# A change to a kernel

A Trainium2 kernel in raw Bass. Each change is traced through the code before it is run; then its result is given, and at the end why.

## The inputs

From the reference program:

~~~python
kernel_name = 'mk_cond_seq_d2_seqx_r4_622d43'
~~~

The reference program's inputs, by name, type and shape:

~~~text
x: float32 [8, 256, 512]
itok_B_17_1546: int32 [8]
itok_B_1_2: int32 [8]
_lenS: int32 [8]
L0_cond_Wq: float32 [512, 512]
L0_cond_Wk: float32 [512, 512]
L0_cond_Wv: float32 [512, 512]
L0_cond_Wp: float32 [512, 512]
L0_cond_bp: float32 [512]
L0_cond_cW1: float32 [512, 2048]
L0_cond_cb1: float32 [2048]
L0_cond_cW2: float32 [2048, 512]
L0_cond_cb2: float32 [512]
L0_cond_mW1: float32 [1024, 2048]
L0_cond_mb1: float32 [2048]
L0_cond_mW2: float32 [2048, 512]
L0_cond_mb2: float32 [512]
L1_cond_W_down: float32 [3, 512, 256]
L1_cond_b_down: float32 [3, 256]
L1_cond_W_up: float32 [3, 256, 512]
L1_cond_b_up: float32 [3, 512]
L1_cond_ln_w: float32 [3, 512]
L1_cond_ln_b: float32 [3, 512]
~~~

## The kernel

This version passes the check below. Parts that the changes do not touch are left out, as marked.

~~~python
from contextlib import ExitStack
import concourse.bass as bass
from concourse import mybir
F32 = mybir.dt.float32
F32R = mybir.dt.float32r
I32 = mybir.dt.int32
ACT = mybir.ActivationFunctionType
ALU = mybir.AluOpType
AX_X = mybir.AxisListType.X
P = 128
LN_EPS = 1e-5
KB = 1024
def build(nc, x, codes, experts, Wq, Wk, Wv, Wp, bp, cW1, cb1, cW2, cb2, mW1, mb1, mW2, mb2,
          W_down, b_down, W_up, b_up, ln_w, ln_b, out):
    B, T, V = x.shape
    H = cW1.shape[1]
    E, _, BN = W_down.shape
    SEQ = 2
    TB = SEQ * T
    NB = B // SEQ
    NBAT = NB // 2
# ... lines 22 to 26 left out
    NQ = H // (2 * P)
    QB = 3 * NQ
    RB = 2 * NQ
    EW = KT * BN
    x_rows = x.rearrange("b t v -> (b t) v")
    out_rows = out.rearrange("b t v -> (b t) v")
    cw1 = cW1.rearrange("(k p) n -> p k n", p=P)
    mw1 = mW1.rearrange("(k p) n -> p k n", p=P)
    cw2 = cW2.rearrange("(c p) n -> p c n", p=P)
    mw2 = mW2.rearrange("(c p) n -> p c n", p=P)
    square = [w.rearrange("(k p) n -> p k n", p=P) for w in (Wq, Wk, Wv, Wp)]
    down_v = W_down.rearrange("e (k p) n -> p (e k) n", p=P)
    up_v = W_up.rearrange("e (k p) n -> p (e k) n", p=P)
    bdown_v = b_down.rearrange("e (m p) -> (e m) p", p=P)
    row_of = lambda a: a.rearrange("(o b) -> o b", o=1)
    ln_v = (ln_w, ln_b)
    bup_v = b_up.rearrange("e (k p) -> (e k) p", p=P)
# ... lines 44 to 49 stand in the diff
    for _, n in BIAS:
        offs.append(at_row)
        at_row += n // P
    NROW = at_row
    BP, CB1, CB2, MB1, MB2 = offs
    with ExitStack() as ctx:
        sb = lambda name, shape, dt=F32: ctx.enter_context(nc.sbuf_tensor(name, shape, dt))
        sem = lambda name: ctx.enter_context(nc.semaphore(name))
        arena = sb("arena", [P, 220 * 256])
        base = nc.sbuf_base - 220 * KB
        at = lambda name, off, shape, dt=F32: nc.alloc_sbuf_tensor_at(name, shape, dt, offset=base + off)
        X0, Y0, W1H, W1R, W2R, SB0, ACC0, R0, S0 = (k * KB for k in (0, 56, 112, 144, 152, 160, 184, 200, 216))
        ident = sb("ident", [P, P])
        bias = sb("bias", [P, NROW])
# ... lines 64 to 79 left out
        stat = sb("stat", [P, TT, 6])
        mv = sb("mv", [P, TT, 2])
        veps = sb("veps", [P, TT])
        rstd = sb("rstd", [P, TT])
        mhalf = sb("mhalf", [P, TT])
        ssum = sb("ssum", [P, 2 * TT])
        nmean = sb("nmean", [P, 2 * TT])
        ssq = sb("ssq", [P, 2 * TT])
        warm = sb("warm", [P, 1])
        ta_hi = at("ta_hi", X0, [P, 7, 2, TB], F32R)
        ta_lo = at("ta_lo", X0 + 28 * KB, [P, 7, 2, TB], F32R)
        tc_hi = at("tc_hi", Y0, [P, 7, 2, TB], F32R)
        tc_lo = at("tc_lo", Y0 + 28 * KB, [P, 7, 2, TB], F32R)
        hid_hi = [at(f"hid_hi{i}", o, [P, 2, 2, 2, TB], F32R) for i, o in enumerate((Y0, X0))]
# ... lines 94 to 101 stand in the diff
        w2_raw = at("w2_raw", W2R, [P, 2, 2, V])
        sbc = at("sbc", SB0, [P, 3, 4, TB])
        acc = at("acc", ACC0, [P, KT, 2 * TB])
        xf = at("xf", R0, [P, 2, KT, TB])
        xs = at("xs", W1H + 16 * KB, [P, 2, KT, TB])
        x_hi = at("x_hi", X0, [P, 2, KT, TB], F32R)
        x_lo = at("x_lo", X0 + 16 * KB, [P, 2, KT, TB], F32R)
        y_hi = [at(f"y_hi{i}", o, [P, KT, TB], F32R) for i, o in enumerate((X0 + 32 * KB, Y0 + 32 * KB))]
        y_lo = [at(f"y_lo{i}", o, [P, KT, TB], F32R) for i, o in enumerate((X0 + 40 * KB, Y0 + 40 * KB))]
        probs = at("probs", X0 + 48 * KB, [P, 2, TT, T])
        aw_hi = [at(f"aw_hi{i}", Y0 + o * KB, [P, KT * V], F32R) for i, o in enumerate((0, 16))]
        aw_lo = [at(f"aw_lo{i}", Y0 + o * KB, [P, KT * V], F32R) for i, o in enumerate((8, 24))]
        pT_hi = [at(f"pT_hi{i}", o, [P, SEQ, TS * T], F32R) for i, o in enumerate((Y0 + 48 * KB, SB0))]
        pT_lo = [at(f"pT_lo{i}", o, [P, SEQ, TS * T], F32R) for i, o in enumerate((Y0 + 52 * KB, SB0 + 4 * KB))]
        vv_hi = [at(f"vv_hi{i}", o, [P, TT, V], F32R) for i, o in enumerate((W1H, SB0 + 8 * KB))]
        vv_lo = [at(f"vv_lo{i}", o, [P, TT, V], F32R) for i, o in enumerate((W1H + 8 * KB, SB0 + 16 * KB))]
        ao = at("ao", ACC0, [P, 2, KT, TB])
        x_raw = at("x_raw", W2R, [P, TT, V])
        sjunk = at("sjunk", X0 + 24 * KB, [P, 5, 2, V])
        t_f = at("t_f", W2R, [P, 2, 2, TB])
        wq_raw = at("wq_raw", W1R, [P, KT, V])
        wk_raw = at("wk_raw", Y0 + 32 * KB, [P, KT, V])
        wv_raw = at("wv_raw", ACC0, [P, KT, V])
        wp_raw = at("wp_raw", ACC0 + 8 * KB, [P, KT, V])
        wt_hi = [at(f"wt_hi{i}", X0 + 16 * i * KB, [P, KT, V], F32R) for i in range(3)]
        wt_lo = [at(f"wt_lo{i}", X0 + (16 * i + 8) * KB, [P, KT, V], F32R) for i in range(3)]
        wp_hi = at("wp_hi", SB0, [P, KT, V], F32R)
        wp_lo = at("wp_lo", SB0 + 8 * KB, [P, KT, V], F32R)
        bias_rows = at("bias_rows", SB0 + 16 * KB, [P, P])
        e_raw = [at(f"e_raw{k}", o, [P, 2, EW]) for k, o in enumerate((W1R, W2R, X0 + 48 * KB))]
        pair = lambda name, off, shape, size: (at(name + "h", off, shape, F32R), at(name + "l", off + size * KB, shape, F32R))
        e_at = {o: pair(f"e{k}", o, [P, SEQ, EW], 8) for k, o in enumerate((SB0, R0, Y0, Y0 + 16 * KB))}
        e_dn = [e_at[o] for o in (SB0, SB0, R0, SB0)]
        e_up = [e_at[o] for o in (R0, R0, Y0, Y0 + 16 * KB)]
        xp = [pair(f"xp{k}", o, [P, KT, TB], 8) for k, o in enumerate((W1H, Y0, Y0 + 32 * KB, W1H))]
        h3 = [pair(f"h3{k}", o, [P, MT, TB], 4) for k, o in enumerate((X0 + 48 * KB, X0 + 32 * KB, W1H + 16 * KB,
                                                                      SB0 + 16 * KB))]
        gel = [at(f"gel{k}", o, [P, MT, TB]) for k, o in enumerate((S0, X0 + 40 * KB, W1H + 24 * KB, S0))]
        ln_p = [at(f"ln_p{k}", o, [P, SEQ, 2, V]) for k, o in enumerate((W2R, Y0, Y0 + 48 * KB, X0))]
        def z_tile(pp, t):
            return acc[:, t, pp * TB:(pp + 1) * TB]
        ps = [ctx.enter_context(nc.psum_tensor(f"bank{i}", [P, 512], F32)) for i in range(8)]
# ... lines 144 to 150 stand in the diff
        w2_in = [sem(f"w2_in{s}") for s in range(2)]
        e_in = [[sem(f"e_in{t}_{s}") for s in range(2)] for t in range(3)]
        pre_in = [sem(f"pre_in{s}") for s in range(3)]
        pre_out = [sem(f"pre_out{s}") for s in range(3)]
        ln_in = [sem(f"ln_in{s}") for s in range(2)]
        stored = [sem(f"stored{s}") for s in range(2)]
        wtr_mm, fold_mm, bias_mm, v_mm, s_mm, pT_mm, down_mm, up_mm, l2_mm = (sem(n) for n in (
            "wtr_mm", "fold_mm", "bias_mm", "v_mm", "s_mm", "pT_mm", "down_mm", "up_mm",
            "l2_mm"))
        tr_mm, y_mm, pv_mm, x_h, ao_done = ([sem(f"{n}{k}") for k in range(KT)] for n in ("tr_mm", "y_mm", "pv_mm", "x_h", "ao_done"))
        z_done = [sem(f"z_done{p}") for p in range(2)]
        p1_mm, p2_mm, p3_mm, p4_mm, p5_mm, p6_mm, p7_mm = (sem(f"p{i}_mm") for i in range(1, 8))
        wtr_hi, wp_h, fold_hi, y_h, v_h, pT_h, exp_done, w1_h1, w1_h2, w2_h, e_h, xp_h, h3_h, t_hi = (
            sem(n) for n in ("wtr_hi", "wp_h", "fold_hi", "y_h", "v_h", "pT_h", "exp_done", "w1_h1",
                             "w1_h2", "w2_h", "e_h", "xp_h", "h3_h", "t_hi"))
        wtr_lo, wp_l, fold_lo, x_l, y_l, v_l, pT_l, w1_l1, w1_l2, w2_l, e_l, xp_l, h3_l, t_lo = (
            sem(n) for n in ("wtr_lo", "wp_l", "fold_lo", "x_l", "y_l", "v_l", "pT_l", "w1_l1", "w1_l2", "w2_l",
                             "e_l", "xp_l", "h3_l", "t_lo"))
        s1_done, s2_done, s5_done, c11_done, c12_done, c22_done, c21_done = (sem(n) for n in (
            "s1_done", "s2_done", "s5_done", "c11_done", "c12_done", "c22_done", "c21_done"))
        g_done = {k: sem(f"g{k}_done") for k in ("11", "12", "22", "21")}
        hid_h = {k: sem(f"hid_h{k}") for k in ("11", "12", "22", "21")}
        hid_l = {k: sem(f"hid_l{k}") for k in ("11", "12", "22", "21")}
        s_step, t_step, evac, resid_done, clip_done = (sem(n) for n in (
            "s_step", "t_step", "evac", "resid_done", "clip_done"))
        consts, iotas, ident_ready, bias_ready, ids_step, ids_ready, cb_step = (sem(n) for n in (
            "consts", "iotas", "ident_ready", "bias_ready", "ids_step", "ids_ready", "cb_step"))
        max_done, nmax_done, rinv_done, probs_done = (sem(n) for n in (
            "max_done", "nmax_done", "rinv_done", "probs_done"))
        sum_done, nmean_done, ssq_done = sem("sum_done"), sem("nmean_done"), sem("ssq_done")
        st_done, ag_done, ve_done, rstd_done, z_cent = (sem(n) for n in (
            "st_done", "ag_done", "ve_done", "rstd_done", "z_cent"))
# ... lines 183 to 188 stand in the diff
        T_NO = {n: k for k, n in enumerate(T_ORDER)}
        W_NO = {n: k for k, n in enumerate(("A11", "A12", "S1", "S2", "A22", "S3", "S4"))}
        BANKS = ((4, 5, 3), (0, 1, 2))
        TR_BANK, Y_BANK, S_BANK, V_BANK = (0, 0, 0, 4), (4, 4, 4, 0), (0, 0, 0, 4), (4, 4, 0, 4)
        E_STAGE = ((0, 0, 0, 0, 0, 0, 0, 0), (0, 0, 1, 1, 2, 2, 0, 0))
        E_LANDS = ((1, 1, 2, 2, 3, 3, 4, 4), (5, 5, 1, 1, 1, 1, 6, 6))
        E_RANK = ((0, 1, 2, 3, 4, 5, 6, 7), (0, 1, 4, 5, 2, 3, 6, 7))
        TILE = {"11": (0, 0, 0), "12": (0, 1, 1), "22": (1, 1, 2), "21": (1, 0, 3)}
        def mm3(dst, w_h, w_l, a_h, a_l, start, stop, **kw):
            nc.tensor.matmul(dst, w_l, a_h, start=start, stop=False, **kw)
            nc.tensor.matmul(dst, w_h, a_h, start=False, stop=False, **kw)
            return nc.tensor.matmul(dst, w_h, a_l, start=False, stop=stop, **kw)
        raws = ((wq_raw, wq_in), (wk_raw, wk_in), (wv_raw, wv_in))
# ... lines 202 to 206 left out
        def pe_prologue(pe):
# ... lines 208 to 210 left out
            def weight_tile(c):
# ... lines 212 to 216 left out
                for k in range(KT):
                    last = nc.tensor.transpose(ps[4 + c % 4][:, k * P:(k + 1) * P], src[:, k, d * P:(d + 1) * P],
                                               ident[:, :])
                last.then_inc(wtr_mm, 1)
            def fold_scores(d):
                pe.wait_ge(wtr_lo, 2 * d + 2)
                for m in range(KT):
                    last = mm3(ps[m][:, :], wt_hi[0][:, d, m * P:(m + 1) * P], wt_lo[0][:, d, m * P:(m + 1) * P],
                               wt_hi[1][:, d, :], wt_lo[1][:, d, :], d == 0, d == KT - 1)
                    if d == KT - 1:
                        last.then_inc(fold_mm, 1)
            def fold_values(m):
                for k in range(KT):
# ... lines 230 to 232 left out
                    last = mm3(ps[4 + m][:, :], wt_hi[2][:, k, m * P:(m + 1) * P], wt_lo[2][:, k, m * P:(m + 1) * P],
                               wp_hi[:, k, :], wp_lo[:, k, :], k == 0, k == KT - 1)
                last.then_inc(fold_mm, 1)
# ... lines 236 to 255 left out
        def pe_tr(pe, n, tiles=range(4)):
            pe.wait_ge(x_in, 16 * (n + 1))
            for k in (3, 0, 1, 2) if n == 2 else tiles:
# ... lines 259 to 267 left out
                for t in range(TT):
                    last = nc.tensor.transpose(ps[TR_BANK[n] + k][:, t * P:(t + 1) * P],
                                               x_raw[:, t, k * P:(k + 1) * P], ident[:, :])
                last.then_inc(tr_mm[k], 1)
        def pe_y(pe, n):
# ... lines 273 to 278 left out
            for k in range(KT):
# ... lines 280 to 282 left out
                for j in (2, 3, 0, 1) if n == 3 else range(KT):
# ... lines 284 to 292 left out
                    last = mm3(ps[Y_BANK[n] + j][:, :], aw_hi[0][:, w], aw_lo[0][:, w], x_hi[:, i, k, :],
                               x_lo[:, i, k, :], k == 0, k == KT - 1)
                    if k == KT - 1:
                        last.then_inc(y_mm[j], 1)
        def pe_scores(pe, n):
            i = n % 2
            pe.wait_ge(y_l, 4 * n + 4)
            for t in range(TT):
# ... lines 301 to 305 left out
                elif n == 2:
                    pe.wait_ge(y_l, 12 + (2, 3, 0, 1).index(t) + 1)
# ... lines 308 to 312 left out
                for k in range(KT):
                    last = mm3(ps[S_BANK[n] + t][:, 0:T], y_hi[i][:, k, t * P:(t + 1) * P],
                               y_lo[i][:, k, t * P:(t + 1) * P], x_hi[:, i, k, seq], x_lo[:, i, k, seq],
                               k == 0, k == KT - 1)
                last.then_inc(s_mm, 1)
        def pe_values(pe, n):
# ... lines 319 to 324 left out
            for t in range(TT):
# ... lines 326 to 334 left out
                for k in range(KT):
                    last = mm3(ps[V_BANK[n] + t][:, :], x_hi[:, i, k, t * P:(t + 1) * P],
                               x_lo[:, i, k, t * P:(t + 1) * P], aw_hi[1][:, k * V:(k + 1) * V],
                               aw_lo[1][:, k * V:(k + 1) * V], k == 0, k == KT - 1)
                last.then_inc(v_mm, 1)
        def pe_probs_T(pe, n):
            i = n % 2
            for b in range(SEQ):
# ... lines 343 to 347 left out
                for u in range(TS):
                    for s in range(TS):
                        last = nc.tensor.transpose(ps[2 * i + b][:, u * T + s * P:u * T + (s + 1) * P],
                                                   probs[:, i, b * TS + s, u * P:(u + 1) * P], ident[:, :])
                last.then_inc(pT_mm, 1)
        def pe_attend(pe, n):
            i = n % 2
            bank0 = 0 if i else 4
            for b in range(SEQ):
                pe.wait_ge(pT_l, 2 * n + b + 1)
                for e in range(KT):
# ... lines 359 to 362 left out
                    for u in range(TS):
                        w = b * TS + u
                        last = mm3(ps[bank0 + e][:, b * T:(b + 1) * T], vv_hi[i][:, w, e * P:(e + 1) * P],
                                   vv_lo[i][:, w, e * P:(e + 1) * P], pT_hi[i][:, b, u * T:(u + 1) * T],
                                   pT_lo[i][:, b, u * T:(u + 1) * T], u == 0, u == TS - 1)
                    if b == SEQ - 1:
                        last.then_inc(pv_mm[e], 1)
# ... lines 370 to 391 left out
        def pe_down(pe, n, parts=(0, 1)):
# ... lines 393 to 395 left out
            for m in parts:
# ... lines 397 to 404 left out
                for s in range(SEQ):
                    pe.wait_ge(e_l, 8 * bb + E_RANK[bb][4 * pp + s] + 1)
                    for k in range(KT):
# ... lines 408 to 410 left out
                        last = mm3(ps[b0 + m][:, s * T:(s + 1) * T], d_hi[:, s, w], d_lo[:, s, w],
                                   p_hi[:, k, s * T:(s + 1) * T], p_lo[:, k, s * T:(s + 1) * T],
                                   k == 0, k == KT - 1)
                last.then_inc(down_mm, 1)
        def pe_up(pe, n):
# ... lines 416 to 436 left out
            for t in range(TT):
                s, tok = t // TS, slice(t * P, (t + 1) * P)
                pe.wait_ge(e_l, 8 * bb + E_RANK[bb][4 * pp + 2 + s] + 1)
                for m in range(MT):
                    w = slice(m * V, (m + 1) * V)
                    last = mm3(ps[b0 + t][:, :], t_hi3[:, m, tok], t_lo3[:, m, tok], u_hi[:, s, w],
                               u_lo[:, s, w], False, True, skip_group_check=True)
                last.then_inc(up_mm, 1)
        def pe_mlp(pe, b):
            def l1(i, bank, w, t, start):
                hi, lo = (tc_hi, tc_lo) if phase_of(i) == 2 else (ta_hi, ta_lo)
                which = phase_of(i) // 2
                if i in (0, 1, 2 * NQ, 2 * NQ + 1):
                    pe.wait_ge(t_lo, 14 * b + 7 * which + T_NO[t] + 1)
                for k in range(2):
                    last = mm3(ps[BANKS[i % 2][bank]][:, :], w1_hi[i % 2][:, W_NO[w], k, :],
                               w1_lo[i % 2][:, W_NO[w], k, :], hi[:, T_NO[t], k, :], lo[:, T_NO[t], k, :],
# ... lines 454 to 462 stand in the diff
                        pe.wait_ge(ao_done[0], 2 * b + 1 + i)
                    l1(i, 0, "A11", "B11", True).then_inc(p1_mm, 1)
                elif which == 2:
                    if i >= 2:
                        pe.wait_ge(c11_done, g - 1)
                    else:
# ... lines 469 to 475 stand in the diff
                        pe.wait_ge(ao_done[3 - i], 2 * b + 2)
                    l1(i, 2, "S1", "T1", True).then_inc(p5_mm, 1)
                else:
                    pe.wait_ge(s1_done, g + 1)
                    l1(i, 0, "S2", "T2", False).then_inc(p6_mm, 1)
# ... lines 481 to 487 stand in the diff
                    pe.wait_ge(c22_done, g + 1)
# ... lines 489 to 495 stand in the diff
                r = l2_of(b, i)
                reg, slot = phase_of(i) // 2, r % 2
                t, j = divmod(k, KT)
                if k == 0:
                    pe.wait_ge(w2_l, r + 1)
                    pe.wait_ge(hid_l["11"], r + 1)
                    pe.wait_ge(hid_l["21"], r + 1)
                elif k == KT:
                    pe.wait_ge(hid_l["12"], r + 1)
                    pe.wait_ge(hid_l["22"], r + 1)
                if 8 * (r - RB * b) + k >= 2:
                    pe.wait_ge(evac, 8 * r + k - 1)
                else:
                    pe.wait_ge(ao_done[2 + k], 2 * b + 1)
                for c in range(2):
                    w = slice(j * P, (j + 1) * P)
                    last = mm3(ps[6 + k % 2][:, :], w2_hi[reg][:, slot, c, w], w2_lo[reg][:, slot, c, w],
                               hid_hi[reg][:, slot, c, t, :], hid_lo[reg][:, slot, c, t, :], c == 0, c == 1)
                last.then_inc(l2_mm, 1)
# ... lines 515 to 517 left out
            for it in range(2, QB + 2):
                new, old, dn = it < QB, 2 <= it - 1 < QB, has_l2(it - 2)
                for step, which in enumerate((1, 2, 7, 5, 6, 4, 3)):
# ... lines 521 to 529 left out
                if dn:
                    l2(it - 2, 7)
        def pe_program(pe):
            pe_prologue(pe)
            for b in range(NBAT):
                pe_attention(pe, b)
                pe_mlp(pe, b)
            pe_down(pe, 2 * NBAT - 2)
            pe_down(pe, 2 * NBAT - 1)
            pe_up(pe, 2 * NBAT - 2)
            pe_up(pe, 2 * NBAT - 1)
        def act_copy(dst, src):
            return nc.scalar.activation(dst, src, ACT.Copy)
        def raw_blocks(i):
# ... lines 544 to 554 stand in the diff
                    for e in range(KT):
                        act.wait_ge(pv_mm[e], 2 * b + 1)
                elif b:
                    act.wait_ge(p3_mm, QB * b)
                    act.wait_ge(xd_out, 32 * b)
# ... lines 560 to 573 stand in the diff
            act.wait_ge(w2_in[r % 2], 16 * (r // 2) + 16)
            if r % RB >= 2:
                act.wait_ge(l2_mm, 8 * (r - 1))
            if i >= NQ:
                act.wait_ge(p3_mm, quad(b, 2 * NQ))
            act_copy(w2_hi[phase_of(i) // 2][:, r % 2, :, :], w2_raw[:, r % 2, :, :]).then_inc(w2_h, 1)
        def act_slot_free(act, b, i, key):
            j = i - 3
            if j < 0:
                return
            if phase_of(j) == 1:
                act.wait_ge(pre_out[j % 3], 16 * pre_count(b, j))
            else:
                act.wait_ge(hid_l[key], l2_of(b, j) + 1)
        def act_s(act, b, i, which):
            g = quad(b, i)
            landed, bank, tile, key, done = {1: (p1_mm, 0, 0, "11", s1_done), 2: (p6_mm, 0, 1, "12", s2_done),
# ... lines 591 to 605 left out
        def act_c21_copy(act, b, i):
            act_slot_free(act, b, i, "21")
            act.wait_ge(p4_mm, quad(b, i) + 1)
            act_copy(sbc[:, i % 3, 3, :], ps[BANKS[i % 2][0]][:, :]).then_inc(c21_done, 1)
        def act_gelu(act, b, i, key):
            g, r = quad(b, i), l2_of(b, i)
# ... lines 612 to 615 left out
            if key == "21" and phase_of(i) == 0:
                act_slot_free(act, b, i, key)
                act.wait_ge(p4_mm, g + 1)
                last = nc.scalar.activation(dst, ps[BANKS[i % 2][0]][:, :], ACT.Gelu, **kw)
                last.then_inc(c21_done, 1)
                act.wait_ge(c21_done, g + 1)
                return
            act.wait_ge({"11": c11_done, "12": c12_done, "22": c22_done, "21": c21_done}[key], g + 1)
            nc.scalar.activation(dst, dst, ACT.Gelu, **kw).then_inc(g_done[key], 1)
        def act_hid(act, b, i, key):
            r = l2_of(b, i)
            c, t, tile = TILE[key]
            reg = phase_of(i) // 2
            if key != "21" or reg:
                act.wait_ge(g_done[key], gelu_count(b, i, key))
            if r % NQ >= 2:
                act.wait_ge(l2_mm, 8 * (r - 2) + 4 + 4 * t)
            elif reg:
                act.wait_ge(p3_mm, quad(b, 2 * NQ))
# ... lines 635 to 641 stand in the diff
            1 for q in range(NQ, i + 1) if q % 3 == i % 3)
        def t_source(which, name):
            if which == 0:
                return ao[:, int(name[2]) - 1, 2 * (int(name[1]) - 1):2 * int(name[1]), :]
            tok = int(name[2]) - 1
            return acc[:, 2 * (int(name[1]) - 1):2 * int(name[1]), tok * TB:(tok + 1) * TB]
        T_SLOT = {"T1": 0, "T2": 1, "T3": 0, "T4": 1}
        T_STEP = {"T1": 1, "T2": 2, "T3": 3, "T4": 4}
        def t_value(which, name):
            return t_source(which, name) if name[0] == "B" else t_f[:, T_SLOT[name], :, :]
        def act_t(act, b, which, name):
            hi = tc_hi if which else ta_hi
            if name[0] == "T":
                act.wait_ge(t_step, 8 * b + 4 * which + T_STEP[name])
            elif which:
                act.wait_ge(evac, 8 * (RB * b + NQ))
# ... lines 658 to 670 left out
        def act_x_copy(act, n):
            for c, k in enumerate((3, 0, 1, 2) if n == 2 else range(KT)):
# ... lines 673 to 701 left out
        def act_expert_piece(act, bb, k):
            pp, part, s = k // 4, k // 2 % 2, k % 2
            n = 2 * bb + pp
            act.wait_ge(e_in[E_STAGE[bb][k]][s], 16 * E_LANDS[bb][k])
            if n == 0:
                if part:
# ... lines 708 to 711 left out
            elif n == 1:
                if part:
# ... lines 714 to 716 left out
            elif n == 2:
                if part:
                    act.wait_ge(p3_mm, QB * NBAT)
                else:
                    act.wait_ge(resid_done, 2 * NBAT)
            elif part:
                act.wait_ge(p3_mm, QB * NBAT)
# ... lines 724 to 726 left out
            dst = (e_up if part else e_dn)[n][0]
            act_copy(dst[:, s, :], e_raw[E_STAGE[bb][k]][:, s, :]).then_inc(e_h, 1)
        def act_xp(act, n):
            bb, pp = divmod(n, 2)
            for j in range(KT):
                act.wait_ge(clip_done, 4 * n + j + 1)
                if j == 0:
# ... lines 734 to 736 left out
                    else:
                        act.wait_ge(p3_mm, QB * (bb + 1))
                act_copy(xp[n][0][:, j, :], acc[:, j, pp * TB:(pp + 1) * TB]).then_inc(xp_h, 1)
        def act_up_bias(act, n):
            bb, pp = divmod(n, 2)
            for j in range(KT):
                act.wait_ge(xp_l, 4 * n + j + 1)
                for s in range(SEQ):
                    c0 = (2 * n + s) * KT + j
                    part = acc[:, j, pp * TB + s * T:pp * TB + (s + 1) * T]
                    last = nc.scalar.activation(part, part, ACT.Identity, bias=bu_all[:, c0:c0 + 1])
                last.then_inc(xb_done, 1)
        def act_down(act, n, parts=(0, 1)):
            bb, pp = divmod(n, 2)
            bank0 = (0, 4, 0, 2)[n]
            for m in parts:
                act.wait_ge(down_mm, 2 * n + m + 1)
                if m == 0:
                    if n == 0:
                        act.wait_ge(w1_l2, 2 * QB)
                    elif n == 1:
                        act.wait_ge(s_mm, 12)
                    elif n == 2:
                        act.wait_ge(p3_mm, QB * NBAT)
# ... lines 761 to 763 left out
                for s in range(SEQ):
# ... lines 765 to 768 left out
                    last = nc.scalar.activation(gel[n][:, m, cols], bank[:, cols], ACT.Gelu,
                                                bias=bd_all[:, c0:c0 + 1])
                last.then_inc(h3_h, 1)
        def act_mlp(act, b, tail):
            cms_t = {10: ("B11", "B21"), 11: ("T1", "B22"), 12: ("T2",), 13: ("T3",), 14: ("T4",)}
            for it in range(QB + 2):
# ... lines 775 to 779 left out
                flat, border = NQ + 2 <= it < 2 * NQ + 2, it == 2 * NQ + 1
# ... lines 781 to 792 left out
                if it in (2, 2 * NQ + 2):
# ... lines 794 to 798 left out
                if 0 < it < QB - 1 and not flat and it not in (2, 2 * NQ + 2):
# ... lines 800 to 836 left out
        def act_prologue(act):
            act.dma_start(exp_i[:, :], row_of(experts)).then_inc(experts_in, 16)
            for c, (i, d) in enumerate(T_SEQ):
# ... lines 840 to 847 left out
            for slot, bank0, tiles in ((0, 0, range(KT)), (1, 4, range(KT - 1))):
                act_tiles(act, fold_mm, slot * KT, bank0,
                          lambda k: aw_hi[slot][:, k * V:(k + 1) * V], fold_hi, tiles)
        def act_attention(act, b):
# ... lines 852 to 854 left out
            if b == 0:
                act_x_hi(act, n)
                act_tiles(act, fold_mm, KT, 4, lambda k: aw_hi[1][:, k * V:(k + 1) * V], fold_hi, (KT - 1,))
# ... lines 858 to 930 left out
        A_NO = {pt: c for c, pt in enumerate(A_STAT)}
        def act_stats(act):
            for c, (pp, t) in enumerate(A_STAT):
# ... lines 934 to 942 left out
        def act_program(act):
            act_prologue(act)
            for b in range(NBAT):
                act_attention(act, b)
                act_mlp(act, b, b + 1 < NBAT)
            act_expert_last(act)
        sub = lambda dst, a, hi: nc.vector.tensor_tensor(dst, a, hi.bitcast(F32), ALU.subtract)
        def dve_y(dve, n):
            for c, j in enumerate((2, 3, 0, 1) if n == 3 else range(KT)):
                dve.wait_ge(y_h, 4 * n + c + 1)
                sub(y_lo[n % 2][:, j, :], ps[Y_BANK[n] + j][:, :], y_hi[n % 2][:, j, :]).then_inc(y_l, 1)
        def dve_tiles(dve, hi_sem, n0, bank0, hi, lo, lo_sem, tiles=range(4)):
            for k in tiles:
# ... lines 956 to 968 stand in the diff
            nc.vector.tensor_tensor(sf[:, 1, :, :], sf[:, 0, :, :], a11, ALU.subtract).then_inc(s_step, 1)
# ... lines 970 to 976 stand in the diff
                if p < 2:
                    sub(w1_lo[i % 2][:, p, :, :], (a11, a12)[p], w1_hi[i % 2][:, p, :, :]).then_inc(w1_l1, 1)
                else:
# ... lines 980 to 986 stand in the diff
            sub(w1_lo[i % 2][:, 5:7, :, :], (s_g if i == 1 else s_f)[:, 2:4, :, :], w1_hi[i % 2][:, 5:7, :, :]).then_inc(w1_l2, 1)
        def dve_w2(dve, b, i):
            r = l2_of(b, i)
            reg = phase_of(i) // 2
            dve.wait_ge(w2_h, r + 1)
            sub(w2_lo[reg][:, r % 2, :, :], w2_raw[:, r % 2, :, :], w2_hi[reg][:, r % 2, :, :]).then_inc(w2_l, 1)
        def dve_s_pre(dve, b, i, which):
            g = quad(b, i)
            landed, bank, tile, done = {1: (p1_mm, 0, 0, s1_done), 2: (p6_mm, 0, 1, s2_done),
                                        5: (p5_mm, 2, 2, s5_done)}[which]
            if i < 2 * NQ + 3:
                dve.wait_ge({1: c11_done, 2: c12_done, 5: c22_done}[which], g - 2)
            else:
# ... lines 1000 to 1003 left out
        in_count = lambda b, i: sum(1 for q in range(2 * NQ + 3, QB) if q % 3 == i % 3) * b + sum(
            1 for q in range(2 * NQ + 3, i + 1) if q % 3 == i % 3)
        def dve_c21_pre(dve, b, i):
            dve.wait_ge(p4_mm, quad(b, i) + 1)
            if i < 2 * NQ + 3:
                dve.wait_ge(c21_done, quad(b, i) - 2)
            dst = sbc[:, i % 3, 3, :]
            nc.vector.tensor_tensor(dst, ps[BANKS[i % 2][0]][:, :], dst, ALU.add).then_inc(c21_done, 1)
        def dve_c(dve, b, i, key):
            g = quad(b, i)
            first, landed, bank, tile, done = {"11": (s1_done, p2_mm, 1, 0, c11_done),
                                               "22": (s5_done, p7_mm, 0, 2, c22_done),
                                               "12": (s2_done, p3_mm, 2, 1, c12_done)}[key]
# ... lines 1017 to 1027 left out
        def dve_evac(dve, b, i, k):
# ... lines 1029 to 1036 left out
            if r % RB == NQ and k == 0:
# ... lines 1038 to 1043 left out
        def dve_t_sum(dve, b, which, name):
# ... lines 1045 to 1047 left out
            if name == "T1":
                if which:
                    dve.wait_ge(evac, 8 * (RB * b + NQ))
                    dve.wait_ge(w2_l, RB * b + NQ)
# ... lines 1052 to 1072 left out
        def dve_resid(dve, b, t):
            if t == 0:
                dve.wait_ge(t_hi, 14 * b + 14)
                dve.wait_ge(t_lo, 14 * b + 14)
                if b:
                    dve.wait_ge(xr_in, 32 * b)
# ... lines 1079 to 1117 left out
        def dve_expert_piece(dve, bb, k):
            pp, part, s = k // 4, k // 2 % 2, k % 2
            hi, lo = (e_up if part else e_dn)[2 * bb + pp]
# ... lines 1121 to 1160 left out
        R_NO = {pt: 4 * NBAT - 3 + c + 1 for c, pt in enumerate(R_TILE)}
# ... lines 1162 to 1206 left out
        def dve_prologue(dve):
# ... lines 1208 to 1216 left out
            for c, (i, d) in enumerate(T_SEQ):
# ... lines 1218 to 1223 left out
            for slot, bank0, tiles in ((0, 0, range(KT)), (1, 4, (0, 1))):
                dve_tiles(dve, fold_hi, slot * KT, bank0, lambda k: aw_hi[slot][:, cols(k)],
                          lambda k: aw_lo[slot][:, cols(k)], fold_lo, tiles)
# ... lines 1227 to 1230 left out
            dve_tiles(dve, fold_hi, KT, 4, lambda k: aw_hi[1][:, cols(k)], lambda k: aw_lo[1][:, cols(k)], fold_lo, (2,))
# ... lines 1232 to 1243 left out
        def dve_attention(dve, b):
# ... lines 1245 to 1247 left out
            if b == 0:
                dve_x_lo(dve, n)
                dve_tiles(dve, fold_hi, KT, 4, lambda k: aw_hi[1][:, k * V:(k + 1) * V],
                          lambda k: aw_lo[1][:, k * V:(k + 1) * V], fold_lo, (KT - 1,))
# ... lines 1252 to 1307 left out
        def dve_mlp_flat(dve, b, it):
            third = it >= 2 * NQ
            if it == 2 * NQ + 1:
# ... lines 1311 to 1326 left out
            if it == NQ + 2:
                dve_evac(dve, b, NQ - 1, 7)
# ... lines 1329 to 1374 left out
        def dve_mlp(dve, b):
            for it in range(QB + 2):
# ... lines 1377 to 1379 left out
                if NQ + 2 <= it < 2 * NQ + 2:
# ... lines 1381 to 1389 left out
                first_down = it == 2 * NQ + 2
# ... lines 1391 to 1481 left out
        def pool_program(pool):
            nc.gpsimd.memset(ident[:, :], 0.0).then_inc(iotas, 1)
            nc.gpsimd.iota(feat_i[:, :], pattern=[[P, KT]], base=0, channel_multiplier=1).then_inc(iotas, 1)
            pool.wait_ge(iotas, 2)
            nc.gpsimd.affine_select(out=ident[:, :], in_=ident[:, :], compare_op=ALU.not_equal, fill=1.0, base=0,
                                    pattern=[[-1, P]], channel_multiplier=1).then_inc(ident_ready, 1)
            pool.wait_ge(consts, 1)
            halves = [slice(2 * h, 2 * h + 2) for h in range(2)]
            singles = [slice(t, t + 1) for t in range(TT)]
            for n in range(NB):
                last = (halves[0], singles[2], singles[3]) if n == NB - 2 else tuple(singles[t] for t in (0, 1, 3, 2))
                for c, part in enumerate(halves if n < NB - 2 else last):
                    pool.wait_ge(ve_done, (2 * n if n < NB - 1 else 2 * NB - 1) + c + 1)
# ... lines 1495 to 1502 stand in the diff
        def load_w2(sp, b, i):
            r = l2_of(b, i)
            src = mw2 if phase_of(i) else cw2
            c = 2 * chunk_of(i)
            sp.dma_start(w2_raw[:, r % 2, :, :], src[:, c:c + 2, :]).then_inc(w2_in[r % 2], 16)
        def load_x(sp, n):
            sp.dma_start(x_raw[:, :, :], x_rows[n * TB:(n + 1) * TB, :].rearrange("(t p) v -> p t v", p=P))\
                .then_inc(x_in, 16)
        def load_piece(sp, bb, k):
            pp, part, s = k // 4, k // 2 % 2, k % 2
            stage = E_STAGE[bb][k]
            e = expert_id(sp, 4 * bb + 2 * pp + s)
            if part:
                sp.dma_start(e_raw[stage][:, s, :].rearrange("p (k n) -> p k n", k=MT),
                             up_v[:, bass.ds(e * MT, MT), :]).then_inc(e_in[stage][s], 16)
            else:
                sp.dma_start(e_raw[stage][:, s, :].rearrange("p (k n) -> p k n", k=KT),
                             down_v[:, bass.ds(e * KT, KT), :]).then_inc(e_in[stage][s], 16)
        def load_norm(sp, n):
            bb, pp = divmod(n, 2)
            for s in range(SEQ):
                e = expert_id(sp, 4 * bb + 2 * pp + s)
                for i, src in enumerate(ln_v):
                    sp.dma_start(ln_p[n][:, s, i, :], src[bass.ds(e, 1), :].to_broadcast([P, V])).then_inc(ln_in[pp], 16)
        def store_pair(sp, n):
            bb, pp = divmod(n, 2)
            for t in range(TT):
                sp.wait_ge(z_done[pp], 4 * bb + t + 1)
# ... lines 1531 to 1539 stand in the diff
                        sp.wait_ge(t_lo, 14 * b + 7 * (it // NQ // 2) + 6 + it % 2)
                    if r >= 2:
                        sp.wait_ge(w2_l, r - 1)
                    load_w2(sp, b, it)
                if it == QB - 2 and b + 1 == NBAT:
# ... lines 1545 to 1551 stand in the diff
                    sp.wait_ge(up_mm, 8 * b)
                    sp.wait_ge(xd_out, 32 * b)
                    for t in range(2):
                        sp.dma_start(xf[:, t, :, :].rearrange("p k n -> p (k n)"), xt_d[t, :, :]).then_inc(xr_in, 16)
                j = it - 1
                if NQ <= j < 2 * NQ - 3:
                    g = quad(b, j)
                    sp.wait_ge(c12_done, g + 1)
                    sp.wait_ge(c21_done, g + 1)
                    sp.dma_start(pre_d[j - NQ, :, :], sbc[:, j % 3, :, :].rearrange("p c n -> p (c n)"))\
                        .then_inc(pre_out[j % 3], 16)
                j = it + 1
                if 2 * NQ + 3 <= j < QB:
                    for key in ("11", "12", "22", "21"):
                        sp.wait_ge(hid_l[key], l2_of(b, j - 3) + 1)
                    src = NQ + chunk_of(j)
# ... lines 1568 to 1570 left out
        def sync_program(sp):
            for i, d in T_SEQ:
                load_weight_tile(sp, i, d)
            sp.dma_start(wp_raw[:, :, :], square[3]).then_inc(wp_in, 16)
            sp.wait_ge(ids_ready, 1)
            for b in range(B):
                e = expert_id(sp, b)
                sp.dma_start(bias_rows[BD + b * MT:BD + (b + 1) * MT, :], bdown_v[bass.ds(e * MT, MT), :]).then_inc(bd_in, 16)
                sp.dma_start(bias_rows[BU + b * KT:BU + (b + 1) * KT, :], bup_v[bass.ds(e * KT, KT), :]).then_inc(bu_in, 16)
            load_x(sp, 0)
            sp.dma_start(codes_i[:, :], row_of(codes).to_broadcast([P, B])).then_inc(codes_in, 16)
            sp.wait_ge(wtr_mm, 2 * KT)
            load_w1(sp, 0, 0)
            load_w1(sp, 0, 1)
            for k in range(KT):
                sp.wait_ge(tr_mm[k], 1)
# ... lines 1587 to 1594 stand in the diff
                load_x(sp, 2 * b)
                sp.wait_ge(w1_l2, 2 * QB * b)
# ... lines 1597 to 1603 stand in the diff
                    sp.dma_start(aw_hi[0][:, cols].bitcast(F32), proj_hi[:, 0, cols]).then_inc(aw_in[2 * h], 16)
                    sp.dma_start(aw_lo[0][:, cols].bitcast(F32), proj_lo[:, 0, cols]).then_inc(aw_in[2 * h], 16)
                for k in range(KT):
                    sp.wait_ge(tr_mm[k], 2 * b + 1)
                load_x(sp, 2 * b + 1)
                sp.dma_start(aw_hi[1][:, :].bitcast(F32), proj_hi[:, 1, :]).then_inc(aw_in[1], 16)
                sp.dma_start(aw_lo[1][:, :].bitcast(F32), proj_lo[:, 1, :]).then_inc(aw_in[1], 16)
                sp.wait_ge(xf_done, 8 * b + 4)
                sp.dma_start(xt_d[0, :, :], xs[:, 0, :, :].rearrange("p k n -> p (k n)")).then_inc(xd_out, 16)
                for k in (2, 3):
                    sp.wait_ge(e_l, 8 * (b - 1) + k - 1)
                    load_piece(sp, b - 1, k)
                for k in range(KT):
                    sp.wait_ge(tr_mm[k], 2 * b + 2)
                load_norm(sp, 2 * b - 2)
                sp.wait_ge(xf_done, 8 * b + 8)
                sp.dma_start(xt_d[1, :, :], xs[:, 1, :, :].rearrange("p k n -> p (k n)")).then_inc(xd_out, 16)
# ... lines 1621 to 1636 left out
            sp.wait_ge(p3_mm, QB * NBAT)
# ... lines 1638 to 1667 left out
def kernel(**inputs):
# ... lines 1669 to 1673 left out
    for name in _INS:
        a = np.ascontiguousarray(inputs[name])
        arrays[f"in_{name}"] = a
        args.append(nc.dram_tensor(f"in_{name}", a.shape, mybir.dt.from_np(a.dtype), kind="ExternalInput").ap())
    shape = inputs['x'].shape
    args.append(nc.dram_tensor("out_0", shape, F32, kind="ExternalOutput").ap())
# ... lines 1680 to 1682 left out
~~~

## The check

Each version is built for the chip and then run in the instruction-level simulator with its race detector on. The run must end, and the outputs must be finite and agree with the reference within bounds. A version can fail by a data race, a semaphore race, a deadlock, NaN or inf, wrong values, a read of memory that it has not written, or a refusal by the build. The simulator fills memory that was never written with NaN and refuses most reads of bytes that still belong to an earlier tile.

## Change 1, to the kernel above

~~~diff
--- before.py
+++ after.py
@@ -44,6 +44,8 @@
     proj_hi = nc.dram_tensor("proj_hi", (P, 2, KT * V), F32, kind="Internal").ap()
     proj_lo = nc.dram_tensor("proj_lo", (P, 2, KT * V), F32, kind="Internal").ap()
     pre_d = nc.dram_tensor("pre_d", (NQ - 3, P, 4 * TB), F32, kind="Internal").ap()
+    KEPT = tuple(range(2, NQ)) + tuple(range(2 * NQ, QB))
+    w1_d = nc.dram_tensor("w1_d", (len(KEPT), P, 2, 7, 2, P), F32, kind="Internal").ap()
     xt_d = nc.dram_tensor("xt_d", (2, P, KT * TB), F32, kind="Internal").ap()
     BIAS = ((bp, V), (cb1, H), (cb2, V), (mb1, H), (mb2, V))
     offs, at_row = [], 0
@@ -94,8 +96,9 @@
         hid_lo = [at(f"hid_lo{i}", o + 16 * KB, [P, 2, 2, 2, TB], F32R) for i, o in enumerate((Y0, X0))]
         w2_hi = [at(f"w2_hi{i}", o + 32 * KB, [P, 2, 2, V], F32R) for i, o in enumerate((Y0, X0))]
         w2_lo = [at(f"w2_lo{i}", o + 40 * KB, [P, 2, 2, V], F32R) for i, o in enumerate((Y0, X0))]
-        w1_hi = [at(f"w1_hi{i}", W1H + o * KB, [P, 7, 2, P], F32R) for i, o in enumerate((18, 0))]
-        w1_lo = [at(f"w1_lo{i}", W1H + (o + 7) * KB, [P, 7, 2, P], F32R) for i, o in enumerate((18, 0))]
+        w1_both = [at(f"w1_both{i}", W1H + o * KB, [P, 2, 7, 2, P], F32R) for i, o in enumerate((18, 0))]
+        w1_hi = [t[:, 0, :, :, :] for t in w1_both]
+        w1_lo = [t[:, 1, :, :, :] for t in w1_both]
         s_f = at("s_f", S0, [P, 4, 2, P])
         s_g = at("s_g", X0 + 52 * KB, [P, 4, 2, P])
         w1_raw = at("w1_raw", W1R, [P, 2, KT, 2 * P])
@@ -144,7 +147,7 @@
         wq_in, wk_in, wv_in = ([sem(f"w{w}_in{t}") for t in range(KT)] for w in "qkv")
         wp_in, bias_in, codes_in, experts_in, bd_in = (sem(n) for n in (
             "wp_in", "bias_in", "codes_in", "experts_in", "bd_in"))
-        proj_out, x_in, xd_out, xr_in = sem("proj_out"), sem("x_in"), sem("xd_out"), sem("xr_in")
+        split_out, x_in, xd_out, xr_in = sem("split_out"), sem("x_in"), sem("xd_out"), sem("xr_in")
         aw_in = [sem(f"aw_in{s}") for s in range(3)]
         bu_in, xf_done, xb_done = sem("bu_in"), sem("xf_done"), sem("xb_done")
         w1_in = [sem(f"w1_in{s}") for s in range(2)]
@@ -183,6 +186,11 @@
         phase_of = lambda i: i // NQ
         chunk_of = lambda i: (i + NQ - 3) % NQ if i >= 2 * NQ else i % NQ
         quad = lambda b, i: QB * b + i
+        is_kept = lambda b, i: b > 0 and i in KEPT
+        split_no = lambda b, i: quad(b, i) - (sum(1 for j in KEPT if j < i) if b else 0)
+        kept_same = lambda b, i: sum(1 for j in KEPT if j < i and j % 2 == i % 2) if b else 0
+        w1_landed = lambda b, i, part=1: 16 * (QB // 2 * b + i // 2 + kept_same(b, i) + part)
+        w1_stored = lambda i: 64 + 16 * sum(1 for j in KEPT if j <= i)
         has_l2 = lambda i: 0 <= i < QB and phase_of(i) != 1
         l2_of = lambda b, i: RB * b + (i if i < NQ else i - NQ)
         T_ORDER = ("B11", "B21", "T1", "B22", "T2", "T3", "T4")
@@ -454,9 +462,12 @@
                                start and k == 0, k == 1, skip_group_check=True)
                 return last
             def first(i, which):
-                g = quad(b, i)
+                g, n = quad(b, i), split_no(b, i)
                 if which == 1:
-                    pe.wait_ge(w1_l1, 3 * g + 2)
+                    if is_kept(b, i):
+                        pe.wait_ge(w1_in[i % 2], w1_landed(b, i, 1))
+                    else:
+                        pe.wait_ge(w1_l1, 3 * n + 2)
                     if i >= 2:
                         pe.wait_ge(c21_done, g - 1)
                     else:
@@ -469,7 +480,8 @@
                         pe.wait_ge(ao_done[1], 2 * b + 1 + i)
                     l1(i, 1, "A12", "B21", True).then_inc(p2_mm, 1)
                 elif which == 5:
-                    pe.wait_ge(w1_l1, 3 * g + 3)
+                    if not is_kept(b, i):
+                        pe.wait_ge(w1_l1, 3 * n + 3)
                     if i >= 2:
                         pe.wait_ge(c12_done, g - 1)
                     else:
@@ -481,7 +493,10 @@
             def second(i, which):
                 g = quad(b, i)
                 if which == 7:
-                    pe.wait_ge(w1_l2, 2 * g + 2)
+                    if is_kept(b, i):
+                        pe.wait_ge(w1_in[i % 2], w1_landed(b, i, 2))
+                    else:
+                        pe.wait_ge(w1_l2, 2 * split_no(b, i) + 2)
                     pe.wait_ge(s2_done, g + 1)
                     l1(i, 0, "S3", "T3", False).then_inc(p7_mm, 1)
                 elif which == 4:
@@ -489,7 +504,7 @@
                     l1(i, 0, "A22", "T4", False).then_inc(p4_mm, 1)
                 else:
                     if i < 2:
-                        pe.wait_ge(w1_l2, 2 * g + 2)
+                        pe.wait_ge(w1_l2, 2 * split_no(b, i) + 2)
                     pe.wait_ge(s5_done, g + 1)
                     l1(i, 2, "S4", "B22", False).then_inc(p3_mm, 1)
             def l2(i, k):
@@ -544,11 +559,15 @@
             raw = w1_raw[:, i % 2, :, :]
             return raw[:, 0:2, 0:P], raw[:, 2:4, 0:P], raw[:, 0:2, P:2 * P], raw[:, 2:4, P:2 * P]
         def act_w1_first(act, b, i, part):
-            g = quad(b, i)
+            if is_kept(b, i):
+                return
+            g, n = quad(b, i), split_no(b, i)
             sf = s_g if i == 1 else s_f
             a11, a12, _, _ = raw_blocks(i)
             if part == 0:
-                act.wait_ge(w1_in[i % 2], 16 * (g // 2) + 16)
+                act.wait_ge(w1_in[i % 2], w1_landed(b, i))
+                if b == 0 and i - 2 in KEPT:
+                    act.wait_ge(split_out, w1_stored(i - 2))
                 if i >= 2:
                     act.wait_ge(p6_mm, g - 1)
                 elif i:
@@ -560,14 +579,16 @@
                 act_copy(w1_hi[i % 2][:, 0, :, :], a11).then_inc(w1_h1, 1)
                 act_copy(w1_hi[i % 2][:, 1, :, :], a12).then_inc(w1_h1, 1)
             else:
-                act.wait_ge(s_step, 4 * g + 3)
+                act.wait_ge(s_step, 4 * n + 3)
                 act_copy(w1_hi[i % 2][:, 2:4, :, :], sf[:, 0:2, :, :]).then_inc(w1_h1, 1)
         def act_w1_second(act, b, i):
-            g = quad(b, i)
+            if is_kept(b, i):
+                return
+            g, n = quad(b, i), split_no(b, i)
             if i >= 2:
                 act.wait_ge(p3_mm, g - 1)
             act_copy(w1_hi[i % 2][:, 4, :, :], raw_blocks(i)[3]).then_inc(w1_h2, 1)
-            act.wait_ge(s_step, 4 * g + 4)
+            act.wait_ge(s_step, 4 * n + 4)
             act_copy(w1_hi[i % 2][:, 5:7, :, :], (s_g if i == 1 else s_f)[:, 2:4, :, :]).then_inc(w1_h2, 1)
         def act_w2(act, b, i):
             r = l2_of(b, i)
@@ -635,7 +656,7 @@
             elif b:
                 act.wait_ge(z_done[1], 4 * b)
             else:
-                act.wait_ge(proj_out, 64)
+                act.wait_ge(split_out, 64)
             act_copy(hid_hi[reg][:, r % 2, c, t, :], sbc[:, i % 3, tile, :]).then_inc(hid_h[key], 1)
         gelu_count = lambda b, i, key: l2_of(b, i) + 1 if key != "21" else NQ * b + (i - 2 * NQ) + 1
         pre_count = lambda b, i: sum(1 for q in range(NQ, 2 * NQ - 3) if q % 3 == i % 3) * b + sum(
@@ -956,13 +977,15 @@
                 dve.wait_ge(hi_sem, n0 + k + 1)
                 sub(lo(k), ps[bank0 + k][:, :], hi(k)).then_inc(lo_sem, 1)
         def dve_s(dve, b, i):
-            g = quad(b, i)
+            if is_kept(b, i):
+                return
+            g = split_no(b, i)
             a11, a12, a21, a22 = raw_blocks(i)
             sf = s_g if i == 1 else s_f
             if g and i != 1:
                 dve.wait_ge(w1_l1, 3 * g)
                 dve.wait_ge(w1_l2, 2 * g)
-            dve.wait_ge(w1_in[i % 2], 16 * (g // 2) + 16)
+            dve.wait_ge(w1_in[i % 2], w1_landed(b, i))
             nc.vector.tensor_tensor(sf[:, 0, :, :], a21, a22, ALU.add).then_inc(s_step, 1)
             nc.vector.tensor_tensor(sf[:, 2, :, :], a11, a21, ALU.subtract).then_inc(s_step, 1)
             dve.wait_ge(s_step, 4 * g + 1)
@@ -970,7 +993,9 @@
             dve.wait_ge(s_step, 4 * g + 3)
             nc.vector.tensor_tensor(sf[:, 3, :, :], a12, sf[:, 1, :, :], ALU.subtract).then_inc(s_step, 1)
         def dve_w1_first(dve, b, i, parts=(0, 1, 2)):
-            g = quad(b, i)
+            if is_kept(b, i):
+                return
+            g = split_no(b, i)
             a11, a12, _, _ = raw_blocks(i)
             for p in parts:
                 dve.wait_ge(w1_h1, 3 * g + p + 1)
@@ -980,7 +1005,9 @@
                     sub(w1_lo[i % 2][:, 2:4, :, :], (s_g if i == 1 else s_f)[:, 0:2, :, :],
                         w1_hi[i % 2][:, 2:4, :, :]).then_inc(w1_l1, 1)
         def dve_w1_second(dve, b, i):
-            g = quad(b, i)
+            if is_kept(b, i):
+                return
+            g = split_no(b, i)
             dve.wait_ge(w1_h2, 2 * g + 1)
             sub(w1_lo[i % 2][:, 4, :, :], raw_blocks(i)[3], w1_hi[i % 2][:, 4, :, :]).then_inc(w1_l2, 1)
             dve.wait_ge(w1_h2, 2 * g + 2)
@@ -1495,8 +1522,20 @@
                     nc.gpsimd.tensor_tensor(rstd[:, part], veps[:, part], mhalf[:, part], ALU.pow).then_inc(rstd_done, 1)
         def expert_id(sp, seq):
             return sp.value_load(exp_id[0:1, seq:seq + 1], min_val=0, max_val=E - 1)
+        def kept_part(t, part):
+            return (t[:, :, 0:4, :, :] if part == 1 else t[:, :, 4:7, :, :]).rearrange("p h w k n -> p h (w k n)")
+        def load_kept(sp, b, i, part):
+            sp.wait_ge(w1_in[i % 2], w1_landed(b, i, part) - 16)
+            if i >= 2:
+                sp.wait_ge(p6_mm if part == 1 else p3_mm, quad(b, i - 2) + 1)
+            sp.dma_start(kept_part(w1_both[i % 2][:, :, :, :, :], part).bitcast(F32),
+                         kept_part(w1_d[KEPT.index(i), :, :, :, :, :], part))\
+                .then_inc(w1_in[i % 2], 16)
+        def store_kept(sp, i):
+            sp.wait_ge(split_out, w1_stored(i) - 16)
+            sp.dma_start(w1_d[KEPT.index(i), :, :, :, :, :].rearrange("p h w k n -> p (h w k n)"),
+                         w1_both[i % 2][:, :, :, :, :].rearrange("p h w k n -> p (h w k n)").bitcast(F32)).then_inc(split_out, 16)
         def load_w1(sp, b, i):
-            g = quad(b, i)
             src = (cw1[:, 0:KT, :], mw1[:, 0:KT, :], mw1[:, KT:2 * KT, :])[phase_of(i)]
             c = chunk_of(i) * 2 * P
             sp.dma_start(w1_raw[:, i % 2, :, :], src[:, :, c:c + 2 * P]).then_inc(w1_in[i % 2], 16)
@@ -1531,9 +1570,19 @@
                 sp.dma_start(out_rows[n * TB + t * P:n * TB + (t + 1) * P, :], z_tile(pp, t)).then_inc(stored[pp], 16)
         def sync_mlp(sp, b):
             for it in range(QB + 2):
-                if it + 2 < QB:
-                    sp.wait_ge(w1_l2, 2 * quad(b, it) + 2)
+                if it + 2 < QB and not is_kept(b, it + 2):
+                    last = max(j for j in range(it + 1) if j % 2 == it % 2 and not is_kept(b, j))
+                    sp.wait_ge(w1_l2, 2 * split_no(b, last) + 2)
+                    if is_kept(b, it):
+                        sp.wait_ge(w1_in[it % 2], w1_landed(b, it, 2))
                     load_w1(sp, b, it + 2)
+                if b == 0 and it in KEPT:
+                    sp.wait_ge(w1_l2, 2 * it + 2)
+                    store_kept(sp, it)
+                if it + 2 < QB and is_kept(b, it + 2):
+                    load_kept(sp, b, it + 2, 1)
+                if 1 <= it < QB - 1 and is_kept(b, it + 1):
+                    load_kept(sp, b, it + 1, 2)
                 if has_l2(it):
                     r = l2_of(b, it)
                     if it in (0, 1, 2 * NQ, 2 * NQ + 1):
@@ -1545,7 +1594,7 @@
                     load_piece(sp, b, 4)
                     load_piece(sp, b, 5)
                 if it == QB and b + 1 == NBAT:
-                    sp.wait_ge(w1_l2, 2 * QB * NBAT)
+                    sp.wait_ge(w1_l2, 2 * split_no(NBAT - 1, QB))
                     load_piece(sp, b, 0)
                     load_piece(sp, b, 1)
                 if b and it == 4:
@@ -1587,8 +1636,8 @@
             load_x(sp, 1)
             sp.wait_ge(fold_lo, 2 * KT)
             for slot in range(2):
-                sp.dma_start(proj_hi[:, slot, :], aw_hi[slot][:, :].bitcast(F32)).then_inc(proj_out, 16)
-                sp.dma_start(proj_lo[:, slot, :], aw_lo[slot][:, :].bitcast(F32)).then_inc(proj_out, 16)
+                sp.dma_start(proj_hi[:, slot, :], aw_hi[slot][:, :].bitcast(F32)).then_inc(split_out, 16)
+                sp.dma_start(proj_lo[:, slot, :], aw_lo[slot][:, :].bitcast(F32)).then_inc(split_out, 16)
             sync_mlp(sp, 0)
             for b in range(1, NBAT):
                 sp.wait_ge(w2_l, RB * b)
@@ -1597,7 +1646,7 @@
                 load_piece(sp, b - 1, 0)
                 load_piece(sp, b - 1, 1)
                 sp.wait_ge(p3_mm, QB * b)
-                sp.wait_ge(proj_out, 64)
+                sp.wait_ge(split_out, 64)
                 half = KT * V // 2
                 for h in range(2):
                     cols = slice(h * half, (h + 1) * half)
~~~

### Trace

1. Hunks in diff order.
 - DRAM: `KEPT`, and the tensor `w1_d`.
 - SBUF: `w1_hi`/`w1_lo` become views of `w1_both`, at W1H+18K (slot 0) and W1H+0 (slot 1).
 - Semaphores: `proj_out` becomes `split_out`.
 - Helpers: `is_kept`, `split_no`, `kept_same`, `w1_landed`, `w1_stored`.
 - PE: steps 1, 5, 7 and 3 get new waits on `w1_in`, `w1_l1`, `w1_l2`.
 - ACT: the W1 split returns early for kept chunks. At b=0 it waits on `split_out`. `act_hid` uses the renamed semaphore.
 - DVE: `dve_s`, `dve_w1_first` and `dve_w1_second` return early and count by `split_no`.
 - SP: `kept_part`, `load_kept`, `store_kept`; a new order in `sync_mlp`; renamed `proj_*` stores and wait; the tail `w1_l2` count.

2. Layout. [7,2,128] fp32 is 7 KiB, so each `w1_both` is 14 KiB. Slot 0 covers W1H+18..32 and slot 1 covers W1H+0..14. Hi sits at offset 0 and lo at 7 KiB, the old addresses, so nothing moves. The transfers merge contiguous free dims, keep partitions in dim 0, and bitcast F32R to F32, so there is no cast on the SP queue. Legal.

3. Counts. The four-entry `TR_BANK` and two-entry `E_LANDS` fit NBAT=2. `split_no` subtracts only the current batch's kept chunks, which is right for b=0 and 1. H is 2048 by the printed inputs, so NQ=8, QB=24. KEPT is then 2..7 and 16..23, 14 chunks.
 - `split_no(1,8)` = 24+8-6 = 26. Batch 1 has split chunks 0 and 1 before it, numbers 24 and 25. Agrees.
 - The tail `2 * split_no(1, 24)` = 2*(48-14) = 68. Splits done are 24+10 = 34, so 68 increments. Agrees.

4. `w1_in`. Can two loads share it in flight? In `load_kept`, `sp.wait_ge(w1_in[i % 2], w1_landed(b, i, part) - 16)` makes every earlier load of that parity land first.
 - First trip, i=2, part 1: the target is 16*(12+1+0+1) = 224 and the wait is 208, batch 0's 12 loads plus chunk 0.
 - Part 2 waits 224 and lands at 240.
 - i=8 (not kept): 16*(12+4+3+1) = 320. Actual loads are 12+1+6+1 = 20. Agrees.
 - For it=6, `load_w1(1, 8)` first waits `w1_landed(b, it, 2)`, so chunk 6 has landed.
 Counts are unambiguous. This also heeds the Trainium skill's DMA page, which warns that two in-flight DMAs on one semaphore can satisfy a wait early.

5. Overwriting W1 in batch 1. Part 1 is w 0:4 (A11, A12, S1, S2), read by steps 1, 2, 5, 6, and the guard is `p6_mm`. Part 2 is A22, S3, S4, read by 7, 4, 3, and the guard is `p3_mm`. The loop order `(1, 2, 7, 5, 6, 4, 3)` makes 6 and 3 the last readers of their parts. The skill's TensorE page says matmuls complete in program order. The peeled first trips are left out, so their step order is not visible. PE also waited on `w1_l1`/`w1_l2` before those steps, which covers WAW against split writes when i=16 follows i=14. Closed for the loop.

6. PE read of kept data. Step 1 waits for part 1 and step 7 for part 2. For i≥2, step 3 follows 7 in program order. Step 5 needs only part 1. Closed.

7. Batch 0 stores. `store_kept(it)` runs after `w1_l2 >= 2 * it + 2`, so both halves are written; `w1_l2` follows `w1_l1` on DVE as far as the printed order goes. It also waits `w1_stored(i) - 16`. For i=2 that is 64, all four `proj_*` DMAs, so `act_hid`'s wait for 64 stays sound. Before chunk i overwrites the slot, ACT waits `w1_stored(i - 2)` if `i - 2 in KEPT`: i=4 waits 80, i=9 waits w1_stored(7)=160, i=23 waits w1_stored(21). DVE's lo writes follow ACT's hi through `w1_h1`. Closed for every store that has a successor chunk in batch 0.

8. The last stores. Who waits for chunks 22 and 23? `store_kept(23)` waits `w1_stored(22)` = 64+16*13 = 272, so store 22 is complete when SP continues. Store 23 raises `split_out` to 288. The waits on `split_out` are: ACT at most w1_stored(21), `act_hid` at 64, `store_kept` at most 272, and batch 1's `sp.wait_ge(split_out, 64)`. None requires 288. The name is new in this diff, so untouched lines cannot carry the missing wait.

9. Does something else order store 23? It reads W1H+0..14K in SBUF. Later writers there include `xp[0]` at W1H, `vv_hi0`/`vv_lo0` at W1H and W1H+8K, and batch 1's chunk 1 split. Chunk 1 at b=1 takes the `elif i` branch, which waits on `pv_mm`, not the store. The `p3_mm` chain orders only PE's reads; PE does not consume the store. `vv` is written after `v_mm`, whose chain starts from `x_in` and `aw_in`; those DMAs were issued by SP after store 23, but issue is not completion. The skill's DMA page says completion is not FIFO per issuing engine and that two DMAs through one engine are not ordered except by a waited semaphore. So the SBUF read is unordered with those writes.

10. The DRAM side. `load_kept(1, 23, ...)` reads `w1_d[13]`, written by store 23. Its waits are `w1_in[1]`, `p6_mm` and `p3_mm`, none on `split_out`. For chunks 2..22 the SP queue itself waited for the store, so those loads are ordered. Only `w1_d[13]` is left without a wait on `split_out` that covers its store. In time the store probably finishes long before, so the values would likely be right, but the race detector judges edges.

11. Possible hang. In batch 1, SP waits for `p6_mm` of chunk `it` before `load_w2(it)`. If ACT waited on `w2_in` for that chunk ahead of its own `act_s`, a cycle would form. The ACT loop order is left out, so this stays open and weak.

12. Weighing. Counts, guards and layout of the kept chunks hold. The final store of batch 0 has no wait on its own completion: its SBUF source is rewritten, and its DRAM target reread, with at most 272 of 288 demanded. That likely holds on every schedule as a missing edge, and the W1H overwrite in batch 1's attention is met first. A hang through hidden ACT order ranks below it. A data race is the forecast; the chief doubt is whether the detector credits the late wait for 64 with every increment already seen.

Verdict before the run: it fails with a data race (chance of passing: 27 in 100).

### Result

The version failed with a data race.

~~~text
RaceCondition: Single-core race (core 0)
WRITE(w1_both0_61) without proper synchronization with prior op READ(w1_both0_61) which is PE instruction #3030, but this WRITE is only synchronized with PE instructions through #3023. The current op is SDMA packets on HWDGE queue of SP (qSPDynamicHW) engines 0,1,2,3,4,5,6,7,8,9,10,11,12,13,14,15 (#139 on engine 0).
Prior Instruction I-9957 :  PE Matmult wait:S[t_lo]>=20 out=[dt.float32@bank4_set:[[512, 128], [1, 512]]] in=[dt.float32r@ta_hi_49_set+5120:[[7168, 128], [1, 512]], dt.float32r@w1_both0_61_set+3072:[[3584, 128], [1, 128]]] start_tensor_calc=False stop_tensor_calc=False tile_size=(128, 128) tile_position=(0, 0) 
Current Instruction I-773 :  SP DMACopy wait:S[p3_mm]>=25 out=[dt.float32@w1_both0_61_set+1024:[[3584, 128], [1792, 2], [1, 768]]] in=[dt.float32@w1_d_set+1024:[[1792, 256], [1, 1], [1, 768]]] queue=qSPDynamicHW mode=Copy oob_is_err=True cce_op=AluOpType.bypass single_packet=False ant_dge_precooked=False  update:S[w1_in0]+=16
~~~

## Trying a fix

Part 2 of kept chunk 2 in batch 1 overwrites `w1_both0` at +1024, the start of A22, S3 and S4. Its wait `p3_mm` >= 25 is `quad(1, 0) + 1` with QB = 24. The unfinished read is at +3072 = 1792 + 5 * 256, S3 of the lo half, against `ta_hi` +5120, T3: step 7 of chunk 0, waiting for `t_lo` >= 20. So chunk 0 runs step 3 before step 7, as `if i < 2` in step 3 suggests; trace step 5 closed only the loop. The `p3_mm` guard in `load_kept` is the fault. A repair must cover the last reader. Step 4 waits for `c22_done`, which follows `p7_mm`, so `p4_mm` covers steps 7 and 4. Trace steps 8 to 10 also name an unawaited store 23; that is mended at the existing `split_out` wait.

~~~diff
--- before.py
+++ after.py
@@ -1529,4 +1529,6 @@
             if i >= 2:
                 sp.wait_ge(p6_mm if part == 1 else p3_mm, quad(b, i - 2) + 1)
+                if part == 2:
+                    sp.wait_ge(p4_mm, quad(b, i - 2) + 1)
             sp.dma_start(kept_part(w1_both[i % 2][:, :, :, :, :], part).bitcast(F32),
                          kept_part(w1_d[KEPT.index(i), :, :, :, :, :], part))\
@@ -1580,8 +1582,4 @@
                     sp.wait_ge(w1_l2, 2 * it + 2)
                     store_kept(sp, it)
-                if it + 2 < QB and is_kept(b, it + 2):
-                    load_kept(sp, b, it + 2, 1)
-                if 1 <= it < QB - 1 and is_kept(b, it + 1):
-                    load_kept(sp, b, it + 1, 2)
                 if has_l2(it):
                     r = l2_of(b, it)
@@ -1591,4 +1589,8 @@
                         sp.wait_ge(w2_l, r - 1)
                     load_w2(sp, b, it)
+                if it + 2 < QB and is_kept(b, it + 2):
+                    load_kept(sp, b, it + 2, 1)
+                if 1 <= it < QB - 1 and is_kept(b, it + 1):
+                    load_kept(sp, b, it + 1, 2)
                 if it == QB - 2 and b + 1 == NBAT:
                     load_piece(sp, b, 4)
@@ -1647,5 +1649,5 @@
                 load_piece(sp, b - 1, 1)
                 sp.wait_ge(p3_mm, QB * b)
-                sp.wait_ge(split_out, 64)
+                sp.wait_ge(split_out, w1_stored(QB - 1))
                 half = KT * V // 2
                 for h in range(2):
~~~

With `p3_mm` and `p4_mm` both awaited, every reader of A22, S3 and S4 is finished before part 2 lands. The longer wait could starve `load_w2`, so the kept loads now follow it; that queue order is the new risk. `split_out` reaches 64 + 14 * 16 = 288 from stores already issued, so that wait ends. A hidden race in batch 1 or a wait in left-out ACT lines is the remaining doubt. Chance of passing: 77 in 100.

The patched version passed the check.

The pass confirms that `p3_mm` and `p4_mm` together close the reported race; it was not run on a chip. The patch adds more order than needed: from chunk 4 on, step 3 already comes last, and kept loads now queue behind the waits for `load_w2`, giving up earlier issue. That move guards against a hang guessed from left-out ACT lines. Neither it nor the 288 wait was tested alone, and neither is needed against the reported race.

## Why change 1 failed

The rule comes from the code and the message: guard an overwrite with the last reader of those bytes, chunk by chunk. From chunk 2 on that is step 3; for chunk 0, and by `if i < 2` likely for chunk 1, it is not.

Before the change ACT rewrote the slot behind the same `p3_mm` count, likely with step 7 covered by earlier waits of its own. SP inherits none of them. A chip can be harmed (not run): the architecture page of the Trainium skill calls unsynchronised access a real hazard.

The trace in hindsight. The class was right, but the cause was wrong: the trace blamed store 23.

Step 5 says rightly that the step order of the peeled trips is left out, but it does not use the printed `if i < 2`, which is evidence of another order. It closed only the loop, which never runs chunks 0 and 1 as `old`. Step 12 is false in saying that the guards of the kept chunks hold: the part 2 guard fails for i=2, and i=3 needs the same test. Its forecast that "the W1H overwrite in batch 1's attention is met first" is false for this check, which reported a `load_kept` in batch 1's MLP instead.

Step 8 is right that nothing waits for 288. Step 9 is false in its conclusion that the SBUF read of store 23 is unordered. The `vv` writes follow the load counted by `x_in`, which SP issues after that store on the same queue, and both transfers span 128 partitions and so use all 16 engines. Within one ring, a later packet's write comes after an earlier packet's read. Step 12 repeats the error in taking the rewritten SBUF source for a missing edge on every schedule. The failing run reported a load issued before `load_kept(1, 23, ...)`, so it does not judge that side, and the patched version supplies the wait. Step 11's hang did not occur in the patched version, but that version also issues `load_w2` ahead of the kept loads, so its pass does not judge the order that step 11 doubted.

To carry over. When a new DMA overwrites a buffer behind one matmul semaphore, find the last matmul reading those bytes separately for peeled first chunks, and use conditions such as `if i < 2` as evidence of a different step order.
